# A change to a kernel

A Trainium2 kernel in Tile. Each change is traced through the code before it is run; then its result is given, and at the end why.

## The inputs

From the reference program:

~~~python
kernel_name = 'mk_cond_seq_d2_seqx_r4_4bc551'
~~~

The reference program's inputs, by name, type and shape:

~~~text
x: float32 [2, 1024, 288]
cond_1152: float32 [2, 288]
L0_cond_W_qkv: float32 [288, 864]
L0_cond_b_qkv: float32 [864]
L0_cond_W_proj: float32 [288, 288]
L0_cond_b_proj: float32 [288]
L0_cond_W_fc1: float32 [288, 1152]
L0_cond_b_fc1: float32 [1152]
L0_cond_W_fc2: float32 [1152, 288]
L0_cond_b_fc2: float32 [288]
L0_cond_W_ada: float32 [288, 1728]
L0_cond_b_ada: float32 [1728]
L1_cond_qkv_w: float32 [288, 864]
L1_cond_qkv_b: float32 [864]
L1_cond_proj_w: float32 [288, 288]
L1_cond_proj_b: float32 [288]
L1_cond_fc1_w: float32 [288, 1152]
L1_cond_fc1_b: float32 [1152]
L1_cond_fc2_w: float32 [1152, 288]
L1_cond_fc2_b: float32 [288]
L1_cond_ada_w: float32 [288, 1728]
L1_cond_ada_b: float32 [1728]
~~~

## The kernel

This version passes the check below. Parts that the changes do not touch are left out, as marked.

~~~python
from contextlib import ExitStack
import concourse.bass as bass
import concourse.tile as tile
from concourse import mybir
from concourse.masks import make_identity
from concourse._compat import with_exitstack
F32 = mybir.dt.float32
F32R = mybir.dt.float32r
BF16 = mybir.dt.bfloat16
I32 = mybir.dt.int32
AF = mybir.ActivationFunctionType
ALU = mybir.AluOpType
AX = mybir.AxisListType
B, T, C = 2, 1024, 288
H, D = 16, 18
FF = 1152
NT = T // 128
NF = FF // 128
EPS = 1e-6
SCALE = float(D) ** -0.5
SLOT = 2688
NSLOT = 8
VW = 320
PASSES = [
# ... lines 25 to 34 left out
class Gen:
    def __init__(self, g):
        self.g, self.done, self.value = g, False, None
    def step(self):
        if not self.done:
            try:
                next(self.g)
            except StopIteration as e:
                self.done, self.value = True, e.value
@with_exitstack
def tile_dit2(ctx: ExitStack, tc: tile.TileContext, x, cond, *rest):
# ... lines 46 to 48 left out
    W = [dict(zip(names, rest[10 * l : 10 * l + 10])) for l in range(2)]
    const = ctx.enter_context(tc.tile_pool(name="const", bufs=1))
    slots = ctx.enter_context(tc.tile_pool(name="slots", bufs=NSLOT))
    work = ctx.enter_context(tc.tile_pool(name="work", bufs=2))
    psum = ctx.enter_context(tc.tile_pool(name="psum", bufs=2, space=bass.MemoryType.PSUM))
    dram = ctx.enter_context(tc.tile_pool(name="dram", bufs=1, space=bass.MemoryType.DRAM))
    def slot(shape, dt, name):
        return slots.tile(shape, dt, tag="slot", name=name)
    def ps_s(name):
        return psum.tile([128, 1024], F32, tag="S", name=name)
    def ps_t(name):
        return psum.tile([128, 512], F32, tag="T", name=name)
    def ps_m(name):
        return psum.tile([128, 512], F32, tag="M", name=name)
    def stg(shape, dt, name):
        return work.tile(shape, dt, tag="stg", name=name, bufs=5)
    def t288(name):
        return work.tile([128, C], F32, tag="t288", name=name, bufs=3)
    def dma(out, in_):
        if out.dtype == F32R:
            out = out.bitcast(F32)
        if in_.dtype == F32R:
            in_ = in_.bitcast(F32)
        nc.sync.dma_start(out=out, in_=in_)
    ident = const.tile([128, 128], F32, name="ident")
    make_identity(nc, ident)
    pbuf = const.tile([128, 2, 4, 512], F32, name="pbuf")
    qbuf = const.tile([128, 4, T], F32R, name="qbuf")
    kbuf = const.tile([128, 4, 2, T], F32R, name="kbuf")
    pflat = pbuf.rearrange("p a b c -> p (a b c)")
    qflat = qbuf.rearrange("p a t -> p (a t)")
    negones = const.tile([128, 128], F32R, name="negones")
    nc.vector.memset(negones.bitcast(F32), -1.0)
    ones = slot([1, T], F32, "ones")
    nc.vector.memset(ones, 1.0)
    nc.vector.memset(kbuf.bitcast(F32), 0.0)
# ... lines 85 to 87 left out
    od = [dram.tile([T, C], F32, name=f"od{b}") for b in range(B)]
    xs = [dram.tile([T, C], F32, name=f"xs{b}") for b in range(B)]
    csil = const.tile([97, 3, B], F32, name="csil")
    adad = [dram.tile([B, 6, C], F32, name=f"adad{l}") for l in range(2)]
    def prep_cond():
        c6 = work.tile([6, 96], F32, name="c6")
        dma(out=c6, in_=cond.rearrange("b (k p) -> (b k) p", p=96))
        pc = ps_m("pc")
        nc.tensor.transpose(pc[:96, :6], c6, ident[:6, :6])
        ce = work.tile([96, 6], F32, name="ce")
        nc.scalar.activation(ce, pc[:96, :6], AF.Exp, scale=-1.0)
        cd = work.tile([96, 6], F32, name="cd")
        nc.vector.tensor_scalar(cd, ce, 1.0, None, ALU.add)
        cr = work.tile([96, 6], F32, name="cr")
# ... lines 102 to 108 left out
        )
    def ada_rows(l, c0, n):
        wa = slot([97, 3, n * C], F32, f"wa{l}{c0}")
        cols = slice(c0 * C, (c0 + n) * C)
        dma(out=wa[:96], in_=W[l]["W_ada"][:, cols].rearrange("(k p) n -> p k n", p=96))
        dma(out=wa[96:97, 2, :], in_=W[l]["b_ada"][cols].unsqueeze(0))
        row = slot([B, n, C], F32, f"adarow{l}{c0}")
        for i in range(n):
            comp = c0 + i
            pa = ps_m(f"pa{l}{comp}")
            for k in range(3):
                kr = 97 if k == 2 else 96
                nc.tensor.matmul(
                    pa[:B, :C],
                    csil[:kr, k, :],
                    wa[:kr, k, i * C : (i + 1) * C],
                    start=(k == 0),
                    stop=(k == 2),
                )
            nc.vector.tensor_scalar(
                row[:, i, :], pa[:B, :C], 1.0 if comp % 3 == 1 else 0.0, None, ALU.add
            )
        dma(out=adad[l][:, c0 : c0 + n, :], in_=row)
    def ada_load(l, which, b):
        ad = work.tile([128, 3, C], F32, tag="ada", name=f"ada{l}{which}{b}", bufs=4)
        dma(
            out=ad.rearrange("p c n -> p (c n)"),
            in_=adad[l][b, 3 * which : 3 * which + 3, :]
            .rearrange("c n -> (c n)")
            .partition_broadcast(128),
        )
        return ad
    def copy(eng, out, in_):
        if eng == "a":
            nc.scalar.copy(out, in_)
        elif eng == "v":
            nc.vector.tensor_copy(out, in_)
        else:
            nc.gpsimd.tensor_copy(out, in_)
    def sub(eng, out, a, b):
        (nc.vector if eng == "v" else nc.gpsimd).tensor_tensor(out, a, b, ALU.subtract)
    def load_stack(w, c0, n, name, eng="gg", raw=None, wt=None):
        if raw is None:
            raw = slot([128, 5, n], F32, name + "r")
        for dst, r0, k, s0 in (
            (0, 0, 128, 0),
            (1, 0, 128, 128),
            (2, 0, 32, 256),
            (2, 32, 96, 0),
            (3, 0, 128, 96),
# ... lines 159 to 169 left out
    def load_fc2(w, name, eng="gg"):
        raw = slot([128, NF, C], F32, name + "r")
        dma(out=raw, in_=w.rearrange("(k p) n -> p k n", p=128))
        wh = slot([128, NF, C], F32R, name + "h")
        wl = slot([128, NF, C], F32R, name + "l")
        copy(eng[0], wh, raw)
        sub(eng[1], wl, raw, wh.bitcast(F32))
        return wh, wl
    def bcast_bias(v, c0, name):
        t = work.tile([128, C], F32, tag="bias", name=name, bufs=2)
        dma(out=t, in_=v[c0 : c0 + C].partition_broadcast(128))
        return t
    def ln_stats(xt, mv, name):
        st = work.tile([128, 6], F32, tag="st", name="st" + name)
        nc.vector.bn_stats(st, xt)
        nc.vector.bn_aggr(mv, st)
    def ln_rstd(mv, n, name):
        v = work.tile([128, n], F32, tag=f"v{n}", name="v" + name)
        nc.vector.tensor_scalar(v, mv[:, :, 1], EPS, None, ALU.add)
        y = work.tile([128, n], F32, tag=f"y{n}", name="y" + name)
        nc.vector.tensor_scalar(y.bitcast(I32), v.bitcast(I32), 1, None, ALU.arith_shift_right)
        nc.vector.tensor_scalar(
            y.bitcast(I32), y.bitcast(I32), -1, 0x5F3759DF, ALU.mult, ALU.add
        )
        nc.vector.tensor_scalar(v, v, -0.5, None, ALU.mult)
        for i in range(3):
            a = work.tile([128, n], F32, tag=f"a{n}", name=f"a{i}" + name)
            nc.vector.tensor_tensor(a, y, y, ALU.mult)
            nc.vector.tensor_tensor(a, a, v, ALU.mult)
            nc.vector.scalar_tensor_tensor(y, a, 1.5, y, ALU.add, ALU.mult)
        return y
    def ln_apply(xt, mean, rs, sc1, sh, name):
        t = t288("lt" + name)
        nc.vector.scalar_tensor_tensor(t, xt, mean, sc1, ALU.subtract, ALU.mult)
        h = t288("lh" + name)
        nc.vector.scalar_tensor_tensor(h, t, rs, sh, ALU.mult, ALU.add)
        return h
    def split_transpose(src, dst, name, ev):
        sp = work.tile([128, 640], F32R, tag="sp", name="sp" + name)
        spf = sp.bitcast(F32)
        nc.scalar.copy(sp[:, 0:C], src)
        nc.vector.tensor_tensor(sp[:, C : 2 * C], src, spf[:, 0:C], ALU.subtract)
        nc.gpsimd.tensor_copy(sp[:, 576:640], spf[:, 224:288])
        pt = ps_s("pt" + name)
        for i in range(5):
            nc.tensor.transpose(pt[:, 128 * i : 128 * (i + 1)], spf[:, 128 * i : 128 * (i + 1)], ident)
        pv = pt[:, 0:640].rearrange("p (k t) -> p k t", t=128)
        if len(dst.shape) == 4:
            pv = pv.rearrange("p k (i r) -> p k i r", r=16)
        if ev == "a":
            nc.scalar.copy(dst, pv)
        else:
            nc.vector.tensor_copy(dst, pv)
    def phase_q(l, b, L):
        src = x[b] if l == 0 else xs[b]
        hT = [slot([128, 5, 512], F32R, f"hT{l}{b}{i}") for i in range(2)]
        V = slot([128, NT, VW], F32, f"V{l}{b}")
        nc.gpsimd.memset(V, 1.0)
        L.V[b] = V
        qks = dram.tile([32, 2, D, T], F32R, name=f"qks{l}{b}")
        L.qks[b] = qks
        for i in range(NT):
            nm = f"q{l}{b}{i}"
            if i % 4 == 0:
                mv = work.tile([128, 4, 2], F32, tag="mv4", name=f"mv{l}{b}{i}")
                xq = []
                for j in range(4):
                    xt = work.tile([128, C], F32, tag="xt", name=f"xt{nm}{j}", bufs=5)
                    dma(out=xt, in_=src[(i + j) * 128 : (i + j + 1) * 128, :])
                    ln_stats(xt, mv[:, j, :], f"{nm}{j}")
                    xq.append(xt)
                rs = ln_rstd(mv, 4, nm)
            j = i % 4
            h = ln_apply(
                xq[j], mv[:, j, 0:1], rs[:, j : j + 1], L.msa[b][:, 1, :], L.msa[b][:, 0, :], nm
            )
            split_transpose(h, hT[i // 4][:, :, (i % 4) * 128 : (i % 4) * 128 + 128], nm, "va"[i % 2])
            yield
        for half in range(2):
# ... lines 249 to 290 left out
    LEAD = 11
    def phase_a(l, L):
        nblk = B * 8
        pairs = {}
        mx = {}
        acc = {}
        P = {}
# ... lines 298 to 310 left out
        def blk(n):
            return n // 8, (n % 8) // 2, n % 2
        later = []
        def s_tile(s, e):
            n, i = divmod(s, 8)
            b, g, half = blk(n)
            if i == 0 and e == 0:
                mx[n] = work.tile([128, 16], F32, tag="mx", name=f"mx{l}{n}", bufs=3)
            qt, pp = divmod(i, 2)
            qst, kt = pairs[(b, 2 * g + pp)]
            tl = ps_s(f"S{l}{s}{e}")
            q0 = half * 512 + qt * 128
            for c in range(2):
                nc.tensor.matmul(
                    tl[:, 512 * c : 512 * c + 512],
                    qst[0:108, q0 : q0 + 128],
                    kt[0:108, e, 512 * c : 512 * c + 512],
                    start=True,
                    stop=True,
                )
            col = 4 * (2 * pp + e) + qt
            nc.vector.tensor_reduce(mx[n][:, col : col + 1], tl, AX.X, ALU.max)
            if i == 7 and e == 1:
                later.append(lambda: max_rows(n))
        def max_rows(n):
            b, g, half = blk(n)
            pm = ps_m(f"pm{l}{n}")
            nc.tensor.transpose(pm[:16, :128], mx[n], ident)
            mr = work.tile([16, 128], F32R, tag="mr", name=f"mr{l}{n}")
            nc.vector.tensor_scalar(mr, pm[:16, :128], -1.0, None, ALU.mult)
            for i in range(2):
                dma(
                    out=pairs[(b, 2 * g + i)][0][108:110, half * 512 : half * 512 + 512],
                    in_=mr[8 * i : 8 * i + 8, :],
                )
        def st_pair(s, pp):
            n, kt_i = divmod(s, 8)
            b, g, half = blk(n)
            p = P[s] = pbuf[:, s % 2]
            qst, kt = pairs[(b, 2 * g + pp)]
            for e in range(2):
                tl = ps_t(f"T{l}{s}{pp}{e}")
                nc.tensor.matmul(
                    tl,
                    kt[0:110, e, kt_i * 128 : kt_i * 128 + 128],
                    qst[0:110, half * 512 : half * 512 + 512],
                    start=True,
                    stop=True,
                )
                nc.scalar.activation(p[:, 2 * pp + e, :], tl, AF.Exp, scale=SCALE)
        def av_step(s):
            n, kt_i = divmod(s, 8)
            b, g, half = blk(n)
            if kt_i == 0:
                acc[n] = ps_m(f"av{l}{n}")
            p = P.pop(s)
            for j in range(4):
                h = 4 * g + j
                nc.tensor.matmul(
                    acc[n][32 * j : 32 * j + 32, :],
                    L.V[b][:, kt_i, 19 * h : 19 * h + 32],
                    p[:, j, :],
                    start=(kt_i == 0),
                    stop=(kt_i == 7),
                )
            if kt_i == 7:
                ot = stg([128, 512], F32, f"ot{l}{n}")
                nc.scalar.copy(ot, acc.pop(n))
                later.append(lambda: finish(n, ot))
        def finish(n, ot):
            b, g, half = blk(n)
            po = ps_m(f"po{l}{n}")
            for q in range(4):
                nc.tensor.transpose(
                    po[:, 128 * q : 128 * q + 128], ot[:, 128 * q : 128 * q + 128], ident
                )
            pv = po.rearrange("p (q j d) -> p q j d", q=4, j=4)
            rd = work.tile([128, 4, 4], F32, tag="rd", name=f"rd{l}{n}")
            nc.vector.reciprocal(rd, pv[:, :, :, D])
            on = work.tile([128, 4, 72], F32, tag="on", name=f"on{l}{n}", bufs=1)
            nc.vector.tensor_tensor(
                on.rearrange("p q (j d) -> p q j d", d=D),
                pv[:, :, :, 0:D],
                rd.unsqueeze(3).to_broadcast([128, 4, 4, D]),
                ALU.mult,
            )
            dma(
                out=od[b][512 * half : 512 * half + 512, 72 * g : 72 * g + 72].rearrange(
                    "(q p) c -> p q c", p=128
                ),
                in_=on,
            )
        nsteps = nblk * 8
        for t in range(-LEAD, nsteps + 1):
# ... lines 405 to 413 left out
            todo, later = later, []
            if 0 <= t < nsteps:
                st_pair(t, 0)
            if 0 < t:
                av_step(t - 1)
            if 0 <= t < nsteps:
                st_pair(t, 1)
            for f in todo:
                f()
            if s < nsteps:
                s_tile(s, 0)
                s_tile(s, 1)
            yield t
        for f in later:
            f()
    def gate_bias(l, b, L):
        g1 = work.tile([128, C], F32, tag="gb1", name=f"gb1{l}{b}", bufs=1)
        nc.gpsimd.tensor_tensor(g1, L.msa[b][:, 2, :], L.bp, ALU.mult)
        g2 = work.tile([128, C], F32, tag="gb2", name=f"gb2{l}{b}", bufs=1)
        nc.gpsimd.tensor_tensor(g2, L.mlp[b][:, 2, :], L.b2, ALU.mult)
        L.gb[b] = (g1, g2)
    def mlp_front(l, b, L, q, rows, osrc):
        if q == 0:
            gate_bias(l, b, L)
        h2 = qflat[:, 1280 * (q % 2) : 1280 * (q % 2) + 1280].rearrange("p (k t) -> p k t", k=5)
        mv = work.tile([128, 2, 2], F32, tag="mv2", name=f"mv2{l}{b}{q}")
        x2 = []
        for i in range(2):
            nm = f"p{l}{b}{q}{i}"
            xt = work.tile([128, C], F32, tag="xt", name="xt" + nm, bufs=5)
            dma(out=xt, in_=rows[i])
            nc.gpsimd.tensor_tensor(xt, xt, L.gb[b][0], ALU.add)
            x2.append(work.tile([128, C], F32, tag="x2", name="x2" + nm, bufs=4))
            oT = work.tile([128, 5, 128], F32R, tag="oT", name="oT" + nm)
            split_transpose(osrc(i), oT, "o" + nm, "v")
            pp = ps_m("pp" + nm)
            for n, (xa, wa, kr) in enumerate(PASSES):
                nc.tensor.matmul(
                    pp[:, :C], oT[:kr, xa, :], L.wp[:kr, wa, :], start=(n == 0), stop=(n == 6)
                )
            t = t288("pt" + nm)
            nc.vector.tensor_tensor(t, pp[:, :C], L.msa[b][:, 2, :], ALU.mult)
            nc.vector.tensor_tensor(x2[i], t, xt, ALU.add)
            ln_stats(x2[i], mv[:, i, :], nm)
            yield
        rs = ln_rstd(mv, 2, f"p{l}{b}{q}")
        for i in range(2):
            nm = f"p{l}{b}{q}{i}"
            h = ln_apply(
                x2[i], mv[:, i, 0:1], rs[:, i : i + 1], L.mlp[b][:, 1, :], L.mlp[b][:, 0, :], nm
            )
            split_transpose(h, h2[:, :, i * 128 : i * 128 + 128], "h" + nm, "a")
            nc.gpsimd.tensor_tensor(x2[i], x2[i], L.gb[b][1], ALU.add)
            yield
        return h2, x2
    def mlp_back(l, b, L, q, h2, x2, dst):
        gelu = AF.Gelu_apprx_tanh if l == 0 else AF.Gelu
        gh = slot([128, NF, 256], F32R, f"gh{l}{b}{q}")
        gl = slot([128, NF, 256], F32R, f"gl{l}{b}{q}")
        for m in range(NF):
            pf = ps_t(f"pf{l}{b}{q}{m}")
            wt = L.w1[m // 3]
            mo = (m % 3) * 128
            for n, (xa, wa, kr) in enumerate(PASSES):
                nc.tensor.matmul(
                    pf[:, :256],
                    wt[:kr, wa, mo : mo + 128],
                    h2[:kr, xa, :],
                    start=(n == 0),
                    stop=(n == 6),
                )
            g = stg([128, 256], F32, f"g{l}{b}{q}{m}")
            bias = L.b1[:, m : m + 1]
            nc.scalar.activation(g, pf[:, :256], gelu, bias=bias)
            nc.scalar.activation(gh[:, m, :], pf[:, :256], gelu, bias=bias)
            nc.vector.tensor_tensor(gl[:, m, :], g, gh[:, m, :].bitcast(F32), ALU.subtract)
            yield
        for i in range(2):
            po = ps_m(f"pz{l}{b}{q}{i}")
            c = slice(i * 128, i * 128 + 128)
            for k in range(NF):
                for n, (g, w) in enumerate(((gh, L.w2h), (gh, L.w2l), (gl, L.w2h))):
                    nc.tensor.matmul(
                        po[:, :C],
                        g[:, k, c],
                        w[:, k, :],
                        start=(k == 0 and n == 0),
                        stop=(k == NF - 1 and n == 2),
                    )
            t = t288(f"zt{l}{b}{q}{i}")
            nc.vector.tensor_tensor(t, po[:, :C], L.mlp[b][:, 2, :], ALU.mult)
            y = t288(f"y{l}{b}{q}{i}")
            nc.vector.tensor_tensor(y, t, x2[i], ALU.add)
            dma(out=dst[i], in_=y)
            yield
    def rows0(t, b, q):
        return [t[b][(2 * q + i) * 128 : (2 * q + i + 1) * 128, :] for i in range(2)]
    def front0(b, q, L):
        def osrc(i):
            ox = work.tile([128, C], F32, tag="ox", name=f"ox{b}{q}{i}")
            dma(out=ox, in_=rows0(od, b, q)[i])
            return ox
        return mlp_front(0, b, L, q, rows0(x, b, q), osrc)
    QPARTS = (0, 1, 0, 1, 0, 2)
    KPARTS = (0, 0, 1, 1, 2, 0)
    def make_masks():
        mq = slot([8, 16 * 256], BF16, "mq")
        m1 = slot([8, 8, 32], F32, "m1")
        nc.vector.tensor_copy(m1, ident[:8, :8].unsqueeze(2).to_broadcast([8, 8, 32]))
        nc.vector.tensor_copy(
            mq.rearrange("p (h n) -> p h n", h=16),
            m1.rearrange("p i r -> p (i r)").unsqueeze(1).to_broadcast([8, 16, 256]),
        )
        mk = slot([8, 16 * 256], BF16, "mk")
        nc.vector.tensor_scalar(mk, mq, -1.0, 1e30, ALU.add, ALU.mult)
        md = dram.tile([2, 8, 16 * 256], BF16, name="md")
        dma(out=md[0], in_=mq)
        dma(out=md[1], in_=mk)
        return md
    def phase_q1(b, qtr, L):
        hT = qflat[:, 2560:3840].rearrange("p (k t) -> p k t", k=5)
        for i in range(2):
            nm = f"r{b}{qtr}{i}"
            xt = work.tile([128, C], F32, tag="xt", name="xt" + nm, bufs=5)
            t0 = qtr * 256 + i * 128
            dma(out=xt, in_=xs[b][t0 : t0 + 128, :])
            mv = work.tile([128, 1, 2], F32, tag="mv1", name="mv" + nm)
            ln_stats(xt, mv[:, 0, :], nm)
            rs = ln_rstd(mv, 1, nm)
            h = ln_apply(xt, mv[:, 0, 0:1], rs, L.msa[b][:, 1, :], L.msa[b][:, 0, :], nm)
            dst = hT.rearrange("p k (i o r) -> p o k i r", i=8, o=2)[:, i]
            split_transpose(h, dst, nm, "va"[i % 2])
            yield
        qkd = dram.tile([32, 3, D, 256], BF16, name=f"qkd{b}{qtr}")
        vd = L.vd[b]
        L.qkd[b, qtr] = qkd
        for mt in range(7):
            mm = min(126, 3 * C - mt * 126)
            wt, wo = L.wqkv[mt // 2], (mt % 2) * 126
            pq = ps_m(f"pq{b}{qtr}{mt}")
            for n, (xa, wa, kr) in enumerate(PASSES):
                nc.tensor.matmul(
# ... lines 556 to 581 left out
    kturn = [0]
    def kview(dt):
        i = kturn[0] % 2
        kturn[0] += 1
        t = kbuf[:, 2 * i : 2 * i + 2].rearrange("p a e t -> p (a e t)")
        return t.bitcast(dt)
    def phase_v1(b, L):
        vt = kview(F32).rearrange("p (h n) -> p h n", h=16)
        nc.gpsimd.memset(vt, 1.0)
        for c in range(4):
            dma(
                out=vt[32 * c : 32 * c + 18],
                in_=L.vd[b][:, :, 256 * c : 256 * c + 256].rearrange("h d n -> d h n"),
            )
        vf = vt.rearrange("p h (i r) -> p (h i) r", r=32)
        L.V = pbuf.rearrange("p o b c -> p o (b c)").rearrange("p o (r c d) -> p o r c d", r=16, c=4)
        for r in range(0, 32, 4):
            pv = ps_m(f"pv{b}{r}")
            for i in range(4):
                nc.tensor.transpose(pv[:, 128 * i : 128 * i + 128], vf[:, :, r + i], ident)
            dst = L.V[:, r // 16, r % 16 : r % 16 + 4].rearrange("p r c d -> p (r c d)")
            if r % 8:
                nc.scalar.copy(dst, pv)
            else:
                nc.vector.tensor_copy(dst, pv)
            yield
    def phase_a1(b, qtr, L, md):
        qkd = L.qkd[b, qtr]
        nm = f"{b}{qtr}"
        kv = kview(BF16).rearrange("p (w h n) -> p w h n", w=2, h=16)
        st = []
        for w, parts in enumerate((QPARTS, KPARTS)):
            t = kv[:, w]
            for k, part in enumerate(parts):
                dma(
                    out=t[18 * k : 18 * k + 18],
                    in_=qkd[16 * w : 16 * w + 16, part].rearrange("h d n -> d h n"),
                )
            dma(out=t[108:116].rearrange("p h n -> p (h n)"), in_=md[w])
            st.append(t.rearrange("p h (i r) -> p (h i) r", r=32))
        qs, ks = st
        yield
        res = []
        for o in range(2):
            on = f"{nm}{o}"
            def grp(t, j, m):
                return t[0:116, :, 16 * o + 4 * m + j]
            mx = work.tile([128, 2, 8], F32, tag="mx1", name="mx" + on)
            for half in range(2):
                ps = ps_s(f"s{half}" + on)
                for i in range(8):
                    m, j = divmod(half * 8 + i, 4)
                    nc.tensor.matmul(
                        ps[:, 128 * i : 128 * i + 128], grp(qs, j, m), grp(ks, j, m), start=True, stop=True
                    )
                nc.vector.tensor_reduce(
                    mx[:, half, :], ps.rearrange("p (g n) -> p g n", n=128), AX.X, ALU.max
                )
            yield
            av = ps_m("av" + on)
            for m in range(4):
                dg = stg([128, 4, 128], F32R, f"dg{m}" + on)
                for j in range(4):
                    i = 4 * m + j
                    nc.vector.tensor_scalar(
                        dg[:, j, :], ident, mx[:, i // 8, i % 8 : i % 8 + 1], None, ALU.mult
                    )
                pt = ps_t(f"t{m}" + on)
                nc.tensor.matmul(pt, negones, dg.rearrange("p j n -> p (j n)"), start=True, stop=False)
                for j in range(4):
                    nc.tensor.matmul(
                        pt[:, 128 * j : 128 * j + 128],
                        grp(ks, j, m),
                        grp(qs, j, m),
                        start=False,
                        stop=(j == 3),
                    )
                P = stg([128, 512], F32, f"P{m}" + on)
                nc.scalar.activation(P, pt, AF.Exp, scale=SCALE)
                for j in range(4):
                    nc.tensor.matmul(
                        av[32 * j : 32 * j + 32, 128 * m : 128 * m + 128],
                        L.V[:, o, 4 * m + j, qtr, :],
                        P[:, 128 * j : 128 * j + 128],
                        start=True,
                        stop=True,
                    )
                yield
            ot = stg([128, 512], F32, "ot" + on)
            nc.scalar.copy(ot, av)
            po = ps_m("po" + on)
            for m in range(4):
                nc.tensor.transpose(
                    po[:, 128 * m : 128 * m + 128], ot[:, 128 * m : 128 * m + 128], ident
                )
            pj = po.rearrange("p (g d) -> p g d", d=32)
            rd = work.tile([128, 16], F32, tag="rd1", name="rd" + on)
            nc.vector.reciprocal(rd, pj[:, :, D])
            ox = work.tile([128, C], F32, tag="ox", name="ox" + on)
            nc.vector.tensor_tensor(
                ox.rearrange("p (g d) -> p g d", d=D),
                pj[:, :, 0:D],
                rd.unsqueeze(2).to_broadcast([128, 16, D]),
                ALU.mult,
            )
            res.append(ox)
            yield
        return res
    def rows1(t, b, qtr):
        v = t[b].rearrange("(h r) c -> h r c", r=64)
        return [v[:, 8 * g : 8 * g + 8, :] for g in (2 * qtr, 2 * qtr + 1)]
    def load_q_weights(l, L):
        w = W[l]
        L.wqk0 = load_stack(w["W_qkv"], 0, 378, f"wqk0{l}", "av")
        L.wqk1 = load_stack(w["W_qkv"], 378, 198, f"wqk1{l}", "av")
        L.wv = load_stack(w["W_qkv"], 576, 288, f"wv{l}", "ag")
        L.bqk = work.tile([128, 5], F32, tag="bqk", name=f"bqk{l}", bufs=1)
        dma(
            out=L.bqk[:126, 0:4], in_=w["b_qkv"][0:504].rearrange("(m p) -> p m", p=126)
        )
        dma(out=L.bqk[:72, 4:5], in_=w["b_qkv"][504:576].unsqueeze(1))
        L.bv = bcast_bias(w["b_qkv"], 2 * C, "bv")
    def load_q_weights1(L):
        w = W[1]
        L.wqkv = []
        for i in range(4):
            n = min(252, 864 - 252 * i)
            raw = pflat[:, 1280 * (i % 3) : 1280 * (i % 3) + 5 * n].rearrange("p (k n) -> p k n", k=5)
            wt = kbuf[:, i].rearrange("p e t -> p (e t)")[:, : 7 * n].rearrange("p (k n) -> p k n", k=7)
            L.wqkv.append(load_stack(w["W_qkv"], 252 * i, n, f"wqkv{i}", "ag", raw, wt))
        L.bqkv = work.tile([128, 7], F32, tag="bqkv", name="bqkv", bufs=1)
        dma(out=L.bqkv[:126, 0:6], in_=w["b_qkv"][0:756].rearrange("(m p) -> p m", p=126))
        dma(out=L.bqkv[:108, 6:7], in_=w["b_qkv"][756:864].unsqueeze(1))
    def load_p_weights(l, L, eng):
        w = W[l]
        L.wp = load_stack(w["W_proj"], 0, C, f"wp{l}", eng)
        L.bp = bcast_bias(w["b_proj"], 0, "bp")
        yield
        L.w1 = []
        for i in range(3):
            L.w1.append(load_stack(w["W_fc1"], 384 * i, 384, f"w1{l}{i}", eng))
            yield
        L.w2h, L.w2l = load_fc2(w["W_fc2"], f"w2{l}", eng)
        L.b1 = work.tile([128, NF], F32, tag="b1", name=f"b1{l}", bufs=1)
        dma(out=L.b1, in_=w["b_fc1"].rearrange("(m p) -> p m", p=128))
        L.b2 = bcast_bias(w["b_fc2"], 0, "b2")
    def drain(g):
        while True:
            try:
                next(g)
            except StopIteration as e:
                return e.value
    def weave(*gens):
        gens = [(g if isinstance(g, Gen) else Gen(g), n) for g, n in gens]
        while not all(g.done for g, _ in gens):
            for g, n in gens:
                for _ in range(n):
                    g.step()
        return [g.value for g, _ in gens]
    prep_cond()
    L = L0 = Block()
    L.V, L.qks, L.gb = [None] * B, [None] * B, [None] * B
    ada_rows(0, 0, 3)
    load_q_weights(0, L)
    L.msa = [ada_load(0, 0, b) for b in range(B)]
    drain(phase_q(0, 0, L))
    ada_rows(0, 3, 3)
    L.mlp = [ada_load(0, 1, b) for b in range(B)]
    A = phase_a(0, L)
    order = tc.manual_schedule(engines={mybir.EngineType.PE})
    order.__enter__()
    Q = phase_q(0, 1, L)
    for i in range(LEAD):
        next(A)
        for _ in range(3):
            next(Q, None)
    drain(Q)
    pw = load_p_weights(0, L, "gg")
    fr = Gen(front0(0, 0, L))
    for t in A:
        if t in (66, 74, 82, 98, 106):
            next(pw, None)
        if t == 10:
            ada_rows(1, 0, 3)
            ada_rows(1, 3, 3)
        if t == 12:
            md = make_masks()
        if t >= 118:
            fr.step()
    order.__exit__(None, None, None)
    P0 = [(b, q) for b in range(B) for q in range(4)]
    L = L1 = Block()
    L.gb = [None] * B
    L.qkd = {}
    L.vd = [dram.tile([16, D, T], F32, name=f"vd{b}") for b in range(B)]
    (cur,) = weave((fr, 1))
    for i, (b, q) in enumerate(P0):
        back = mlp_back(0, b, L0, q, *cur, rows0(xs, b, q))
        fr = front0(*P0[i + 1], L0) if i + 1 < len(P0) else iter(())
        if b == 1:
            if q == 0:
                load_q_weights1(L1)
                L1.msa = [ada_load(1, 0, b) for b in range(B)]
            _, cur, _ = weave((back, 1), (fr, 1), (phase_q1(0, q, L1), 1))
        else:
            _, cur = weave((back, 1), (fr, 1))
    pw = load_p_weights(1, L, "ag")
    for qtr in range(4):
        weave((phase_q1(1, qtr, L), 1), (pw, 1))
    drain(pw)
    L.mlp = [ada_load(1, 1, b) for b in range(B)]
    drain(phase_v1(0, L))
    ox = drain(phase_a1(0, 0, L, md))
    for i, (b, q) in enumerate(P0):
        fr = mlp_front(1, b, L, q, rows1(xs, b, q), lambda i: ox[i])
        if i + 1 < len(P0):
            nb, nq = P0[i + 1]
            if nq == 0:
                drain(phase_v1(nb, L))
            cur, nox = weave((fr, 1), (phase_a1(nb, nq, L, md), 2))
        else:
            cur = drain(fr)
            nox = None
        drain(mlp_back(1, b, L, q, *cur, rows1(out, b, q)))
        ox = nox
_INS = [
    "x",
    "cond_1152",
# ... lines 810 to 830 left out
_OUTS = [((2, 1024, 288), "float32")]
def kernel(**inputs):
# ... lines 833 to 839 left out
    for name in _INS:
        a = _np.ascontiguousarray(inputs[name])
        arrays[f"in_{name}_dram"] = a
        args.append(nc.dram_tensor(f"in_{name}_dram", a.shape, _mybir.dt.from_np(a.dtype), kind="ExternalInput").ap())
    for i, (shape, dtype) in enumerate(_OUTS):
        dt = _mybir.dt.from_np(_np.dtype(dtype))
        args.append(nc.dram_tensor(f"out_{i}_dram", shape, dt, kind="ExternalOutput").ap())
# ... lines 847 to 852 left out
~~~

## The check

Each version is built for the chip and then run in the instruction-level simulator with its race detector on. The run must end, and the outputs must be finite and agree with the reference within bounds. A version can fail by a data race, a semaphore race, a deadlock, NaN or inf, wrong values, a read of memory that it has not written, or a refusal by the build. The simulator fills memory that was never written with NaN and refuses most reads of bytes that still belong to an earlier tile. Tile gives a tile its slot at its first write; tiles of one tag take their slots in the order in which the code first writes them, while other ready work may be reordered; a deadlock over slots is found when the kernel is built. The race detector takes semaphore waits and drains, with what follows from them, as order. Queue order serves between TensorE's matmuls and transposes, except in the row-tile case below; on another engine it does not order a compute instruction's write after an earlier compute instruction's read, whatever the distance. It also counts as data races, when nothing orders them, two engines on one PSUM bank and 32-partition quadrant, reads included; two matmuls from different row tiles of one tiling mode into one bank and quadrant; and two Pool instructions in which different Q7 cores both read or both write the same 16 partitions, the cores being counted from each operand's start partition. A wait on an engine's compute instruction covers its earlier compute instructions. Most reads of SBUF or PSUM bytes last written under another tensor's name are refused, padding included.

## Change 1, to the kernel above

~~~diff
--- before.py
+++ after.py
@@ -61,7 +61,7 @@
     def ps_m(name):
         return psum.tile([128, 512], F32, tag="M", name=name)
     def stg(shape, dt, name):
-        return work.tile(shape, dt, tag="stg", name=name, bufs=5)
+        return work.tile(shape, dt, tag="stg", name=name, bufs=4)
     def t288(name):
         return work.tile([128, C], F32, tag="t288", name=name, bufs=3)
     def dma(out, in_):
@@ -77,8 +77,6 @@
     kbuf = const.tile([128, 4, 2, T], F32R, name="kbuf")
     pflat = pbuf.rearrange("p a b c -> p (a b c)")
     qflat = qbuf.rearrange("p a t -> p (a t)")
-    negones = const.tile([128, 128], F32R, name="negones")
-    nc.vector.memset(negones.bitcast(F32), -1.0)
     ones = slot([1, T], F32, "ones")
     nc.vector.memset(ones, 1.0)
     nc.vector.memset(kbuf.bitcast(F32), 0.0)
@@ -129,13 +127,11 @@
                 row[:, i, :], pa[:B, :C], 1.0 if comp % 3 == 1 else 0.0, None, ALU.add
             )
         dma(out=adad[l][:, c0 : c0 + n, :], in_=row)
-    def ada_load(l, which, b):
-        ad = work.tile([128, 3, C], F32, tag="ada", name=f"ada{l}{which}{b}", bufs=4)
+    def ada_load(l, c0, n, b):
+        ad = work.tile([128, n, C], F32, tag=f"ada{c0}", name=f"ada{l}{c0}{b}")
         dma(
             out=ad.rearrange("p c n -> p (c n)"),
-            in_=adad[l][b, 3 * which : 3 * which + 3, :]
-            .rearrange("c n -> (c n)")
-            .partition_broadcast(128),
+            in_=adad[l][b, c0 : c0 + n, :].rearrange("c n -> (c n)").partition_broadcast(128),
         )
         return ad
     def copy(eng, out, in_):
@@ -204,22 +200,23 @@
         h = t288("lh" + name)
         nc.vector.scalar_tensor_tensor(h, t, rs, sh, ALU.mult, ALU.add)
         return h
-    def split_transpose(src, dst, name, ev):
-        sp = work.tile([128, 640], F32R, tag="sp", name="sp" + name)
+    def split(src, name):
+        sp = work.tile([128, 640], F32R, tag="sp", name="sp" + name, bufs=4)
         spf = sp.bitcast(F32)
         nc.scalar.copy(sp[:, 0:C], src)
         nc.vector.tensor_tensor(sp[:, C : 2 * C], src, spf[:, 0:C], ALU.subtract)
         nc.gpsimd.tensor_copy(sp[:, 576:640], spf[:, 224:288])
+        return spf
+    def transpose(spf, dst, name, ev):
         pt = ps_s("pt" + name)
         for i in range(5):
             nc.tensor.transpose(pt[:, 128 * i : 128 * (i + 1)], spf[:, 128 * i : 128 * (i + 1)], ident)
         pv = pt[:, 0:640].rearrange("p (k t) -> p k t", t=128)
         if len(dst.shape) == 4:
             pv = pv.rearrange("p k (i r) -> p k i r", r=16)
-        if ev == "a":
-            nc.scalar.copy(dst, pv)
-        else:
-            nc.vector.tensor_copy(dst, pv)
+        copy(ev, dst, pv)
+    def split_transpose(src, dst, name, ev):
+        transpose(split(src, name), dst, name, ev)
     def phase_q(l, b, L):
         src = x[b] if l == 0 else xs[b]
         hT = [slot([128, 5, 512], F32R, f"hT{l}{b}{i}") for i in range(2)]
@@ -234,7 +231,7 @@
                 mv = work.tile([128, 4, 2], F32, tag="mv4", name=f"mv{l}{b}{i}")
                 xq = []
                 for j in range(4):
-                    xt = work.tile([128, C], F32, tag="xt", name=f"xt{nm}{j}", bufs=5)
+                    xt = work.tile([128, C], F32, tag="xt", name=f"xt{nm}{j}", bufs=4)
                     dma(out=xt, in_=src[(i + j) * 128 : (i + j + 1) * 128, :])
                     ln_stats(xt, mv[:, j, :], f"{nm}{j}")
                     xq.append(xt)
@@ -387,7 +384,8 @@
             pv = po.rearrange("p (q j d) -> p q j d", q=4, j=4)
             rd = work.tile([128, 4, 4], F32, tag="rd", name=f"rd{l}{n}")
             nc.vector.reciprocal(rd, pv[:, :, :, D])
-            on = work.tile([128, 4, 72], F32, tag="on", name=f"on{l}{n}", bufs=1)
+            on = work.tile([128, C], F32, tag="ox", name=f"on{l}{n}")
+            on = on.rearrange("p (q c) -> p q c", q=4)
             nc.vector.tensor_tensor(
                 on.rearrange("p q (j d) -> p q j d", d=D),
                 pv[:, :, :, 0:D],
@@ -414,21 +412,21 @@
             todo, later = later, []
             if 0 <= t < nsteps:
                 st_pair(t, 0)
-            if 0 < t:
-                av_step(t - 1)
-            if 0 <= t < nsteps:
-                st_pair(t, 1)
             for f in todo:
                 f()
             if s < nsteps:
                 s_tile(s, 0)
                 s_tile(s, 1)
+            if 0 <= t < nsteps:
+                st_pair(t, 1)
+            if 0 < t:
+                av_step(t - 1)
             yield t
         for f in later:
             f()
     def gate_bias(l, b, L):
         g1 = work.tile([128, C], F32, tag="gb1", name=f"gb1{l}{b}", bufs=1)
-        nc.gpsimd.tensor_tensor(g1, L.msa[b][:, 2, :], L.bp, ALU.mult)
+        nc.gpsimd.tensor_tensor(g1, L.gate[b][:, 0, :], L.bp, ALU.mult)
         g2 = work.tile([128, C], F32, tag="gb2", name=f"gb2{l}{b}", bufs=1)
         nc.gpsimd.tensor_tensor(g2, L.mlp[b][:, 2, :], L.b2, ALU.mult)
         L.gb[b] = (g1, g2)
@@ -437,34 +435,45 @@
             gate_bias(l, b, L)
         h2 = qflat[:, 1280 * (q % 2) : 1280 * (q % 2) + 1280].rearrange("p (k t) -> p k t", k=5)
         mv = work.tile([128, 2, 2], F32, tag="mv2", name=f"mv2{l}{b}{q}")
-        x2 = []
-        for i in range(2):
-            nm = f"p{l}{b}{q}{i}"
-            xt = work.tile([128, C], F32, tag="xt", name="xt" + nm, bufs=5)
+        x2, xin, so, sh = [], [], [], []
+        nms = [f"p{l}{b}{q}{i}" for i in range(2)]
+        for i, nm in enumerate(nms):
+            xt = work.tile([128, C], F32, tag="xt", name="xt" + nm, bufs=4)
             dma(out=xt, in_=rows[i])
             nc.gpsimd.tensor_tensor(xt, xt, L.gb[b][0], ALU.add)
+            xin.append(xt)
             x2.append(work.tile([128, C], F32, tag="x2", name="x2" + nm, bufs=4))
-            oT = work.tile([128, 5, 128], F32R, tag="oT", name="oT" + nm)
-            split_transpose(osrc(i), oT, "o" + nm, "v")
+            so.append(split(osrc(i), "o" + nm))
+        yield
+        oT = []
+        for i, nm in enumerate(nms):
+            oT.append(work.tile([128, 5, 128], F32R, tag="oT", name="oT" + nm))
+            transpose(so[i], oT[i], "o" + nm, "v")
+            yield
+        for i, nm in enumerate(nms):
             pp = ps_m("pp" + nm)
             for n, (xa, wa, kr) in enumerate(PASSES):
                 nc.tensor.matmul(
-                    pp[:, :C], oT[:kr, xa, :], L.wp[:kr, wa, :], start=(n == 0), stop=(n == 6)
+                    pp[:, :C], oT[i][:kr, xa, :], L.wp[:kr, wa, :], start=(n == 0), stop=(n == 6)
                 )
             t = t288("pt" + nm)
-            nc.vector.tensor_tensor(t, pp[:, :C], L.msa[b][:, 2, :], ALU.mult)
-            nc.vector.tensor_tensor(x2[i], t, xt, ALU.add)
+            nc.vector.tensor_tensor(t, pp[:, :C], L.gate[b][:, 0, :], ALU.mult)
+            nc.vector.tensor_tensor(x2[i], t, xin[i], ALU.add)
             ln_stats(x2[i], mv[:, i, :], nm)
-            yield
+            if i == 0:
+                yield
         rs = ln_rstd(mv, 2, f"p{l}{b}{q}")
-        for i in range(2):
-            nm = f"p{l}{b}{q}{i}"
+        for i, nm in enumerate(nms):
             h = ln_apply(
                 x2[i], mv[:, i, 0:1], rs[:, i : i + 1], L.mlp[b][:, 1, :], L.mlp[b][:, 0, :], nm
             )
-            split_transpose(h, h2[:, :, i * 128 : i * 128 + 128], "h" + nm, "a")
+            sh.append(split(h, "h" + nm))
             nc.gpsimd.tensor_tensor(x2[i], x2[i], L.gb[b][1], ALU.add)
-            yield
+        yield
+        for i, nm in enumerate(nms):
+            transpose(sh[i], h2[:, :, i * 128 : i * 128 + 128], "h" + nm, "a")
+            if i == 0:
+                yield
         return h2, x2
     def mlp_back(l, b, L, q, h2, x2, dst):
         gelu = AF.Gelu_apprx_tanh if l == 0 else AF.Gelu
@@ -488,24 +497,23 @@
             nc.scalar.activation(gh[:, m, :], pf[:, :256], gelu, bias=bias)
             nc.vector.tensor_tensor(gl[:, m, :], g, gh[:, m, :].bitcast(F32), ALU.subtract)
             yield
+        pz = ps_s(f"pz{l}{b}{q}")
+        terms = [(k, g, w) for k in range(NF) for g, w in ((gh, L.w2h), (gh, L.w2l), (gl, L.w2h))]
         for i in range(2):
-            po = ps_m(f"pz{l}{b}{q}{i}")
-            c = slice(i * 128, i * 128 + 128)
-            for k in range(NF):
-                for n, (g, w) in enumerate(((gh, L.w2h), (gh, L.w2l), (gl, L.w2h))):
-                    nc.tensor.matmul(
-                        po[:, :C],
-                        g[:, k, c],
-                        w[:, k, :],
-                        start=(k == 0 and n == 0),
-                        stop=(k == NF - 1 and n == 2),
-                    )
+            po = pz[:, 512 * i : 512 * i + C]
+            for n, (k, g, w) in enumerate(terms):
+                nc.tensor.matmul(
+                    po, g[:, k, i * 128 : i * 128 + 128], w[:, k, :], start=(n == 0), stop=(n == 26)
+                )
+                if n % 9 == 8 and n < 26:
+                    yield
             t = t288(f"zt{l}{b}{q}{i}")
-            nc.vector.tensor_tensor(t, po[:, :C], L.mlp[b][:, 2, :], ALU.mult)
+            nc.vector.tensor_tensor(t, po, L.mlp[b][:, 2, :], ALU.mult)
             y = t288(f"y{l}{b}{q}{i}")
             nc.vector.tensor_tensor(y, t, x2[i], ALU.add)
             dma(out=dst[i], in_=y)
-            yield
+            if i == 0:
+                yield
     def rows0(t, b, q):
         return [t[b][(2 * q + i) * 128 : (2 * q + i + 1) * 128, :] for i in range(2)]
     def front0(b, q, L):
@@ -524,26 +532,31 @@
             mq.rearrange("p (h n) -> p h n", h=16),
             m1.rearrange("p i r -> p (i r)").unsqueeze(1).to_broadcast([8, 16, 256]),
         )
-        mk = slot([8, 16 * 256], BF16, "mk")
-        nc.vector.tensor_scalar(mk, mq, -1.0, 1e30, ALU.add, ALU.mult)
-        md = dram.tile([2, 8, 16 * 256], BF16, name="md")
+        mk = slot([10, 16 * 256], BF16, "mk")
+        nc.vector.memset(mk, 1.0)
+        nc.vector.tensor_scalar(mk[:8], mq, -1.0, 1e30, ALU.add, ALU.mult)
+        md = [dram.tile([n, 16 * 256], BF16, name=f"md{n}") for n in (8, 10)]
         dma(out=md[0], in_=mq)
         dma(out=md[1], in_=mk)
         return md
     def phase_q1(b, qtr, L):
         hT = qflat[:, 2560:3840].rearrange("p (k t) -> p k t", k=5)
+        sp = []
         for i in range(2):
             nm = f"r{b}{qtr}{i}"
-            xt = work.tile([128, C], F32, tag="xt", name="xt" + nm, bufs=5)
+            xt = work.tile([128, C], F32, tag="xt", name="xt" + nm, bufs=4)
             t0 = qtr * 256 + i * 128
             dma(out=xt, in_=xs[b][t0 : t0 + 128, :])
             mv = work.tile([128, 1, 2], F32, tag="mv1", name="mv" + nm)
             ln_stats(xt, mv[:, 0, :], nm)
             rs = ln_rstd(mv, 1, nm)
             h = ln_apply(xt, mv[:, 0, 0:1], rs, L.msa[b][:, 1, :], L.msa[b][:, 0, :], nm)
+            sp.append(split(h, nm))
+        yield
+        for i in range(2):
             dst = hT.rearrange("p k (i o r) -> p o k i r", i=8, o=2)[:, i]
-            split_transpose(h, dst, nm, "va"[i % 2])
-            yield
+            transpose(sp[i], dst, f"r{b}{qtr}{i}", "va"[i])
+        yield
         qkd = dram.tile([32, 3, D, 256], BF16, name=f"qkd{b}{qtr}")
         vd = L.vd[b]
         L.qkd[b, qtr] = qkd
@@ -617,62 +630,61 @@
                     out=t[18 * k : 18 * k + 18],
                     in_=qkd[16 * w : 16 * w + 16, part].rearrange("h d n -> d h n"),
                 )
-            dma(out=t[108:116].rearrange("p h n -> p (h n)"), in_=md[w])
+            dma(out=t[108 : 116 + 2 * w].rearrange("p h n -> p (h n)"), in_=md[w])
             st.append(t.rearrange("p h (i r) -> p (h i) r", r=32))
         qs, ks = st
         yield
-        res = []
+        mrow = []
         for o in range(2):
             on = f"{nm}{o}"
-            def grp(t, j, m):
-                return t[0:116, :, 16 * o + 4 * m + j]
-            mx = work.tile([128, 2, 8], F32, tag="mx1", name="mx" + on)
+            mx = work.tile([128, 16], F32, tag="mx1", name="mx" + on)
             for half in range(2):
                 ps = ps_s(f"s{half}" + on)
                 for i in range(8):
-                    m, j = divmod(half * 8 + i, 4)
+                    r = 16 * o + 8 * half + i
                     nc.tensor.matmul(
-                        ps[:, 128 * i : 128 * i + 128], grp(qs, j, m), grp(ks, j, m), start=True, stop=True
-                    )
-                nc.vector.tensor_reduce(
-                    mx[:, half, :], ps.rearrange("p (g n) -> p g n", n=128), AX.X, ALU.max
-                )
-            yield
-            av = ps_m("av" + on)
-            for m in range(4):
-                dg = stg([128, 4, 128], F32R, f"dg{m}" + on)
-                for j in range(4):
-                    i = 4 * m + j
-                    nc.vector.tensor_scalar(
-                        dg[:, j, :], ident, mx[:, i // 8, i % 8 : i % 8 + 1], None, ALU.mult
-                    )
-                pt = ps_t(f"t{m}" + on)
-                nc.tensor.matmul(pt, negones, dg.rearrange("p j n -> p (j n)"), start=True, stop=False)
-                for j in range(4):
-                    nc.tensor.matmul(
-                        pt[:, 128 * j : 128 * j + 128],
-                        grp(ks, j, m),
-                        grp(qs, j, m),
-                        start=False,
-                        stop=(j == 3),
-                    )
-                P = stg([128, 512], F32, f"P{m}" + on)
-                nc.scalar.activation(P, pt, AF.Exp, scale=SCALE)
-                for j in range(4):
-                    nc.tensor.matmul(
-                        av[32 * j : 32 * j + 32, 128 * m : 128 * m + 128],
-                        L.V[:, o, 4 * m + j, qtr, :],
-                        P[:, 128 * j : 128 * j + 128],
+                        ps[:, 128 * i : 128 * i + 128],
+                        qs[0:116, :, r],
+                        ks[0:116, :, r],
                         start=True,
                         stop=True,
                     )
+                nc.vector.tensor_reduce(
+                    mx[:, 8 * half : 8 * half + 8], ps.rearrange("p (g n) -> p g n", n=128), AX.X, ALU.max
+                )
+                if half:
+                    mh = work.tile([128, 2, 16], BF16, tag="mh", name="mh" + on)
+                    nc.vector.tensor_scalar(mh[:, 0, :], mx, -1.0, None, ALU.mult)
+                    nc.vector.scalar_tensor_tensor(
+                        mh[:, 1, :], mx, -1.0, mh[:, 0, :], ALU.mult, ALU.subtract
+                    )
+                    for k in range(2):
+                        dma(out=qs[116 + k : 117 + k, :, 16 * o : 16 * o + 16], in_=mh[:, k, :])
                 yield
-            ot = stg([128, 512], F32, "ot" + on)
-            nc.scalar.copy(ot, av)
+        av = [None, None]
+        P = {}
+        res = []
+        def av_step(o, m):
+            if m == 0:
+                av[o] = ps_m(f"av{nm}{o}")
+            for j in range(4):
+                nc.tensor.matmul(
+                    av[o][32 * j : 32 * j + 32, 128 * m : 128 * m + 128],
+                    L.V[:, o, 4 * m + j, qtr, :],
+                    P[o, m][:, 128 * j : 128 * j + 128],
+                    start=True,
+                    stop=True,
+                )
+            if m == 3:
+                ot = stg([128, 512], F32, f"ot{nm}{o}")
+                nc.scalar.copy(ot, av[o])
+                av[o] = ot
+        def finish(o):
+            on = f"{nm}{o}"
             po = ps_m("po" + on)
             for m in range(4):
                 nc.tensor.transpose(
-                    po[:, 128 * m : 128 * m + 128], ot[:, 128 * m : 128 * m + 128], ident
+                    po[:, 128 * m : 128 * m + 128], av[o][:, 128 * m : 128 * m + 128], ident
                 )
             pj = po.rearrange("p (g d) -> p g d", d=32)
             rd = work.tile([128, 16], F32, tag="rd1", name="rd" + on)
@@ -685,7 +697,28 @@
                 ALU.mult,
             )
             res.append(ox)
+        units = [(o, m) for o in range(2) for m in range(4)]
+        for n, (o, m) in enumerate(units):
+            pt = ps_t(f"t{nm}{o}{m}")
+            for j in range(4):
+                r = 16 * o + 4 * m + j
+                nc.tensor.matmul(
+                    pt[:, 128 * j : 128 * j + 128],
+                    ks[0:118, :, r],
+                    qs[0:118, :, r],
+                    start=True,
+                    stop=True,
+                )
+            P[o, m] = stg([128, 512], F32, f"P{nm}{o}{m}")
+            nc.scalar.activation(P[o, m], pt, AF.Exp, scale=SCALE)
+            if n:
+                av_step(*units[n - 1])
+            if n == 6:
+                finish(0)
             yield
+        av_step(1, 3)
+        yield
+        finish(1)
         return res
     def rows1(t, b, qtr):
         v = t[b].rearrange("(h r) c -> h r c", r=64)
@@ -743,12 +776,14 @@
     L.V, L.qks, L.gb = [None] * B, [None] * B, [None] * B
     ada_rows(0, 0, 3)
     load_q_weights(0, L)
-    L.msa = [ada_load(0, 0, b) for b in range(B)]
+    L.msa = [ada_load(0, 0, 2, b) for b in range(B)]
     drain(phase_q(0, 0, L))
     ada_rows(0, 3, 3)
-    L.mlp = [ada_load(0, 1, b) for b in range(B)]
+    L.gate = [ada_load(0, 2, 1, b) for b in range(B)]
+    L.mlp = [ada_load(0, 3, 3, b) for b in range(B)]
     A = phase_a(0, L)
-    order = tc.manual_schedule(engines={mybir.EngineType.PE})
+    PE, ACT = mybir.EngineType.PE, mybir.EngineType.Activation
+    order = tc.manual_schedule(engines={PE})
     order.__enter__()
     Q = phase_q(0, 1, L)
     for i in range(LEAD):
@@ -757,6 +792,7 @@
             next(Q, None)
     drain(Q)
     pw = load_p_weights(0, L, "gg")
+    P0 = [(b, q) for b in range(B) for q in range(4)]
     fr = Gen(front0(0, 0, L))
     for t in A:
         if t in (66, 74, 82, 98, 106):
@@ -766,44 +802,63 @@
             ada_rows(1, 3, 3)
         if t == 12:
             md = make_masks()
-        if t >= 118:
+        if t >= 120:
             fr.step()
     order.__exit__(None, None, None)
-    P0 = [(b, q) for b in range(B) for q in range(4)]
+    order = tc.manual_schedule(engines={PE, ACT})
+    order.__enter__()
+    def run(pattern, **gens):
+        for c in pattern.replace(" ", ""):
+            if gens[c] is not None:
+                gens[c].step()
+        for c, g in gens.items():
+            while c != "A" and g is not None and not g.done:
+                g.step()
     L = L1 = Block()
     L.gb = [None] * B
     L.qkd = {}
     L.vd = [dram.tile([16, D, T], F32, name=f"vd{b}") for b in range(B)]
-    (cur,) = weave((fr, 1))
+    load_q_weights1(L1)
+    run("", F=fr)
     for i, (b, q) in enumerate(P0):
-        back = mlp_back(0, b, L0, q, *cur, rows0(xs, b, q))
-        fr = front0(*P0[i + 1], L0) if i + 1 < len(P0) else iter(())
-        if b == 1:
+        bk = Gen(mlp_back(0, b, L0, q, *fr.value, rows0(xs, b, q)))
+        fr = Gen(front0(*P0[i + 1], L0)) if i < 7 else None
+        if i == 2:
+            L1.msa = [ada_load(1, 0, 2, b) for b in range(B)]
+        qn = Gen(phase_q1(*P0[i - 2], L1)) if i >= 2 else None
+        run("FBBFFQBBFBFBBQBBQ QBFQBQFBQBQBQB", B=bk, F=fr, Q=qn)
+    pw = Gen(load_p_weights(1, L, "ag"))
+    for i in (6, 7):
+        run("QQWQQWQQWQQWQ", Q=Gen(phase_q1(*P0[i], L)), W=pw)
+    L.gate = [ada_load(1, 2, 1, b) for b in range(B)]
+    L.mlp = [ada_load(1, 3, 3, b) for b in range(B)]
+    def attn(i):
+        def g():
+            b, q = P0[i]
             if q == 0:
-                load_q_weights1(L1)
-                L1.msa = [ada_load(1, 0, b) for b in range(B)]
-            _, cur, _ = weave((back, 1), (fr, 1), (phase_q1(0, q, L1), 1))
+                yield from phase_v1(b, L)
+            return (yield from phase_a1(b, q, L, md))
+        return Gen(g())
+    def front1(i, ox):
+        b, q = P0[i]
+        return Gen(mlp_front(1, b, L, q, rows1(xs, b, q), lambda k: ox[k]))
+    an = [attn(i) for i in range(8)]
+    run("", X=an[0])
+    fr = front1(0, an[0].value)
+    run("AAAAAAAA FFF AA F A F AA F A F AAA", A=an[1], F=fr)
+    for i, (b, q) in enumerate(P0):
+        bk = Gen(mlp_back(1, b, L, q, *fr.value, rows1(out, b, q)))
+        pv = an[i + 1] if i < 7 else None
+        ac = an[i + 2] if i < 6 else None
+        pre = "A" * (9 if i == 2 else 1)
+        if pv is not None:
+            bk.step()
+            run("X", X=pv)
+            fr = front1(i + 1, pv.value)
         else:
-            _, cur = weave((back, 1), (fr, 1))
-    pw = load_p_weights(1, L, "ag")
-    for qtr in range(4):
-        weave((phase_q1(1, qtr, L), 1), (pw, 1))
-    drain(pw)
-    L.mlp = [ada_load(1, 1, b) for b in range(B)]
-    drain(phase_v1(0, L))
-    ox = drain(phase_a1(0, 0, L, md))
-    for i, (b, q) in enumerate(P0):
-        fr = mlp_front(1, b, L, q, rows1(xs, b, q), lambda i: ox[i])
-        if i + 1 < len(P0):
-            nb, nq = P0[i + 1]
-            if nq == 0:
-                drain(phase_v1(nb, L))
-            cur, nox = weave((fr, 1), (phase_a1(nb, nq, L, md), 2))
-        else:
-            cur = drain(fr)
-            nox = None
-        drain(mlp_back(1, b, L, q, *cur, rows1(out, b, q)))
-        ox = nox
+            fr = None
+        run(pre + "BBFB AFF BABF ABF ABB BABA FF BAABAABAABA", A=ac, B=bk, F=fr)
+    order.__exit__(None, None, None)
 _INS = [
     "x",
     "cond_1152",
~~~

### Trace

1. Hunks in order.
 - `stg` goes from 5 to 4 bufs.
 - `negones` is removed.
 - `ada_load` gets tags `ada0`, `ada2`, `ada3`, two bufs each.
 - `split_transpose` is cut into `split` (tag `sp`, 4 bufs) and `transpose` (PSUM `S`).
 - `xt` drops to 4 bufs; `on` moves to tag `ox`.
 - In `phase_a`, `todo` and `s_tile` move before `st_pair(t, 1)` and `av_step`.
 - `mlp_front` is staged; `mlp_back` accumulates in one `S` tile `pz`.
 - `make_masks` makes 8- and 10-row DRAM tiles; `phase_q1` is staged.
 - `phase_a1` carries the row maximum in rows 116 and 117 of `qs`, with an `av_step` one unit late.
 - The driver uses `run` patterns and orders PE, then PE and ACT, by code.

2. Space. Net per partition: negones -512, stg -2048, ada 13824 to 4608+2304+6912 = 13824, sp +5120, xt -1152, on -1152, mh +128. That is +384 bytes. Visible sum:
 - const: 512+16384+16384+32768+32 = 66080.
 - slots: 8*10752 = 86016.
 - work: stg 8192, t288 3456, ada 13824, sp 10240, xt 4608, x2 4608, oT 5120, ox 2304, gb 2304, bias 2304, mr 1024, c6 768, small tiles about 1850; about 60600.

 Tiles in left-out lines (prep_cond, phase_q, 85 to 87) could add a little, so the full total cannot be formed. What is visible fits, narrowly.

3. ada tags. `ada0` holds two L0 tiles, last read in `phase_q(0, 1)`; `L1.msa` comes at i == 2, later. `ada2` of L0 is last read by front0 of P0[7], run at i = 6; `L.gate` for layer 1 is loaded after the loop. `ada3` of L0 is last read by `mlp_back` at i = 7, also earlier. `gate_bias` and `pp` now index `L.gate[b][:, 0, :]`, which is component 2, set on both L0 and L1 before use.

4. `phase_a` order. At t, `st_pair(t, 0)` and `st_pair(t, 1)` write `pbuf[:, t % 2]` and `av_step(t - 1)` reads the other half. Does the maximum still arrive in time? For block n, s = 8n+7 falls at t = 8n-4, and `max_rows` runs at t = 8n-3, before 8n. `finish(n)` at t = 8n+9 takes an M tile, then `av_step` opens `acc[n+1]`; at most two M tiles live. At t = 128 `av_step(127)` appends the last finish, which the closing loop runs. M slots come from a free pool, since the old code already passed many `pa` tiles beside a live `acc`.

5. Front at t >= 120. `mlp_front` has seven steps: so; oT0; oT1; pp0; pp1 with sh; two h2 transposes. Steps run at t = 120 to 126, so `fr` ends inside the loop. `pw` finished at t = 106, so `L.b2` exists. h2 lands in `qflat[0:1280]` at t = 125 and 126, later than before, and Tile orders it against earlier reads. `finish(14)` at t = 121 takes an `ox` after both front `ox` tiles were split.

6. Slots under code order in layer 0. Pattern `FBBFFQBBFBFBBQ...`: F1 takes so0, so1; F2 and F3 release them; Q1 takes two `sp`; F5 takes sh0, sh1: four live, four bufs. Then Q2 transposes. `xt`: F1 two, Q1 two: four. `x2`: back's two and front's two. `oT`: two. `pz` holds one S slot while the transposes of F6 and F7 use the other in turn. Every release precedes, in code, the write that needs it, so ordering ACT adds no cycle.

7. `pz` banks. Halves start at columns 0 and 512, separate banks; 288 columns fit one. 27 terms, start at n = 0, stop at n = 26. DVE reads bank one while PE writes bank two. No clash.

8. Data in layer 0. At i, Q handles P0[i-2], whose `xs` rows were written by back i-2. i = 7 gives P0[5]; the two later runs do P0[6] and P0[7]. `load_q_weights1` now precedes the loop: it writes `pbuf` and `kbuf` after all `phase_a` accesses in code, and no `kview` occurs until `phase_v1`.

9. New rows. `t[108 : 116 + 2 * w]` is 108:116 for w = 0 and 108:118 for w = 1; `md[1]` has ten rows, rows 8 and 9 being 1.0 from the memset. `qs` rows 116, 117 come from `mh` by DMA: destination [1,128,16], source [128,16], 2048 elements each. The first scores read only 0:116. `pt` reads 0:118; for o = 0 only r in 0..15, written by then; o = 1 likewise. Does mx line up? Score partitions are (h i), column 8*half+i is r-16*o, and the destination (h i) r matches. `mh[:, 1]` = -mx - mh[:, 0]. Any residual shift is common to all keys of a query and cancels in the division. Masked entries keep -1e30 and exp gives 0.

10. `pt` flags. Four start=True matmuls in one bank on disjoint columns; the Trainium skill's PSUM page says first_mm clears bits, not data, and nothing accumulates, so each block survives.

11. `phase_a1` has 15 steps: load, four score steps, eight units, av(1,3), finish(1). Live `stg` at unit 4: P03, P10, ot0; at unit 6: P11, P12, ot0. In the main pattern B1 to B9 (the g tiles) are done before A6, the first P; ot1 waits over only one g. Within 4. M: av0 closes at unit 4, av1 opens at unit 5, `po` or `pp` uses the other slot.

12. `ox`, two bufs. First run: A8, then F1 consumes an[0]'s pair, and an[1] `finish(0)` is A12. Main: F1 comes after A1, `finish(0)` at A12. With 14 A steps `finish(1)` is left to the next `run("X", X=pv)`, before the next F1.

13. `pbuf` and `kbuf` reuse. At i = 2 an[3] is finished by X before an[4] runs `phase_v1(1)`; pre = 9 covers its eight yields plus the load. kview halves: v0=0, a0=1, a1=0, a2=1, a3=0, v1=1, a4=0; each earlier user is done in code before its half returns.

14. Weighing. The riskiest new access is the `qs[116 + k : 117 + k, ...]` DMA read by `pt`; the 10-row mask and the per-o write close it. The remaining doubt is the narrow space total with unseen tiles, and slot deadlock under ACT order, which the counts do not show. The forecast is a pass.

Verdict before the run: it passes the check (chance of passing: 79 in 100).

### Result

The version passed the check.

## Why change 1 passed

A near version deadlocked:

~~~text
DeadlockException: Deadlock detected!
Tile b11_8514 (needed by I-8515, InstDMACopy from kernel.py::72) is waiting for a slot of tag 'b1' of pool 'work' (bufs=1); all of that tag's slots are held by b10_4224.
Tile gb201_5939 (needed by I-5940, InstTensorTensor from kernel.py::433) is waiting for a slot of tag 'gb2' of pool 'work' (bufs=1); all of that tag's slots are held by gb200_4562.
Tile ada100_5446 (needed by I-5447, InstDMACopy from kernel.py::72) is waiting for a slot of tag 'ada' of pool 'work' (bufs=4); all of that tag's slots are held by ada000_168, ada001_170, ada010_627, ada011_629.
[cut]
~~~

From that version to this one:

~~~diff
--- before.py
+++ after.py
@@ -128,11 +128,9 @@
             )
         dma(out=adad[l][:, c0 : c0 + n, :], in_=row)
-    def ada_load(l, which, b):
-        ad = work.tile([128, 3, C], F32, tag="ada", name=f"ada{l}{which}{b}", bufs=4)
+    def ada_load(l, c0, n, b):
+        ad = work.tile([128, n, C], F32, tag=f"ada{c0}", name=f"ada{l}{c0}{b}")
         dma(
             out=ad.rearrange("p c n -> p (c n)"),
-            in_=adad[l][b, 3 * which : 3 * which + 3, :]
-            .rearrange("c n -> (c n)")
-            .partition_broadcast(128),
+            in_=adad[l][b, c0 : c0 + n, :].rearrange("c n -> (c n)").partition_broadcast(128),
         )
         return ad
@@ -429,5 +427,5 @@
     def gate_bias(l, b, L):
         g1 = work.tile([128, C], F32, tag="gb1", name=f"gb1{l}{b}", bufs=1)
-        nc.gpsimd.tensor_tensor(g1, L.msa[b][:, 2, :], L.bp, ALU.mult)
+        nc.gpsimd.tensor_tensor(g1, L.gate[b][:, 0, :], L.bp, ALU.mult)
         g2 = work.tile([128, C], F32, tag="gb2", name=f"gb2{l}{b}", bufs=1)
         nc.gpsimd.tensor_tensor(g2, L.mlp[b][:, 2, :], L.b2, ALU.mult)
@@ -460,5 +458,5 @@
                 )
             t = t288("pt" + nm)
-            nc.vector.tensor_tensor(t, pp[:, :C], L.msa[b][:, 2, :], ALU.mult)
+            nc.vector.tensor_tensor(t, pp[:, :C], L.gate[b][:, 0, :], ALU.mult)
             nc.vector.tensor_tensor(x2[i], t, xin[i], ALU.add)
             ln_stats(x2[i], mv[:, i, :], nm)
@@ -779,8 +777,9 @@
     ada_rows(0, 0, 3)
     load_q_weights(0, L)
-    L.msa = [ada_load(0, 0, b) for b in range(B)]
+    L.msa = [ada_load(0, 0, 2, b) for b in range(B)]
     drain(phase_q(0, 0, L))
     ada_rows(0, 3, 3)
-    L.mlp = [ada_load(0, 1, b) for b in range(B)]
+    L.gate = [ada_load(0, 2, 1, b) for b in range(B)]
+    L.mlp = [ada_load(0, 3, 3, b) for b in range(B)]
     A = phase_a(0, L)
     PE, ACT = mybir.EngineType.PE, mybir.EngineType.Activation
@@ -826,5 +825,5 @@
         fr = Gen(front0(*P0[i + 1], L0)) if i < 7 else None
         if i == 2:
-            L1.msa = [ada_load(1, 0, b) for b in range(B)]
+            L1.msa = [ada_load(1, 0, 2, b) for b in range(B)]
         qn = Gen(phase_q1(*P0[i - 2], L1)) if i >= 2 else None
         run("FBBFFQBBFBFBBQBBQ QBFQBQFBQBQBQB", B=bk, F=fr, Q=qn)
@@ -832,5 +831,6 @@
     for i in (6, 7):
         run("QQWQQWQQWQQWQ", Q=Gen(phase_q1(*P0[i], L)), W=pw)
-    L.mlp = [ada_load(1, 1, b) for b in range(B)]
+    L.gate = [ada_load(1, 2, 1, b) for b in range(B)]
+    L.mlp = [ada_load(1, 3, 3, b) for b in range(B)]
     def attn(i):
         def g():
~~~

The easiest place to break was `L1.msa = [ada_load(1, 0, 2, b) for b in range(B)]` at `i == 2`, issued while layer 0's gates are still needed. Tag `ada0` holds only components 0 and 1, last read in `phase_q(0, 1)`, so its two slots are free.

In the near version each `msa` tile also held the gate, and `ada000, ada001, ada010, ada011` filled all four `ada` slots; `ada100` waited. `ada000` is last read by the gate multiply of `front0(0, 3)`, at the fifth F of the `i == 2` run. The likely cycle has five links:
- Q1's `nc.scalar.copy` needs `ada100`.
- ACT runs in code order, so the GELUs of the third and fourth B wait behind that copy.
- The fifth B then finds no `T` slot.
- PE order puts the second `pp` matmuls after the fifth B.
- So the gate read that frees `ada000` never comes.

The message lists the waits but does not name this chain; the `b11` and `gb201` waits look downstream. The rule comes from the code and the message: a slot returns only after its tile's last reader, so where no other slot of the tag can come free, that reader must not stand behind the new tile's user through an ordered engine. `L.gate` and `L.mlp` reload after the loop.

On a chip. No chip run of this version is shown, and a pass in the simulator leaves that open.

The trace in hindsight. The forecast was right. Step 3 decided it: `ada0` last read in `phase_q(0, 1)`, `ada2` by the front of P0[7] at i = 6, `ada3` by `mlp_back` at i = 7, each before its reload. Step 14 ranked the `qs` row DMA as riskiest, while the near run failed in the `ada` tag that step 3 had closed. Recounted without change: 384 bytes net, 7 front steps, 15 `phase_a1` steps, 14 A steps per usual run, four `sp` live.



Step 2's total omits unseen tiles, and step 4 takes `s` from left-out lines and leans on the earlier pass for M slots. The result settles the doubts about space and slot deadlock.

To carry over. When a next-phase load moves ahead of work still running and engines are held to code order, list the last reader of every part of each tile holding that tag's slots. A part needed past that load, such as the gate here, can be given its own tag.
